# A change to a kernel

A Trainium2 kernel in raw Bass. Each change is traced through the code before it is run; then its result is given, and at the end why.

## The inputs

From the reference program:

~~~python
kernel_name = 'mk_adj_ffn_d1_adj_r2_e019e5'
_drawn_inputs = setup_inputs
def setup_inputs(seed: int=0):
    np.random.seed(seed)
    _w = jnp.asarray
    def _rec_inputs():
        import jax
        import jax.numpy as jnp
        _gk = jax.random.key(seed)
        x = -0.0005207 + 1.001 * jax.random.normal(jax.random.fold_in(_gk, 1), (8192, 128), jnp.float32)
        _a = jax.random.bernoulli(jax.random.fold_in(_gk, 2), 0.000488281, (8192, 8192))
        _a = jnp.logical_or(_a, jnp.swapaxes(_a, -1, -2))
        _a = jnp.logical_or(_a, jnp.eye(8192, dtype=bool))
        _af = _a.astype(jnp.float32)
        _af = _af * jax.random.uniform(jax.random.fold_in(_gk, 3), (8192, 8192), jnp.float32, 0.05, 1)
        adj = _af
        return (x, adj)
    x, adj = _rec_inputs()
    def _L0_gnn_setup():
        import jax, jax.numpy as jnp
        import numpy as np
        N = 4096
        F_IN = 128
        F_OUT = 128
        key = jax.random.key(seed)
        k1, k2, k3 = jax.random.split(key, 3)
        H = jax.random.normal(k1, (N, F_IN), dtype=jnp.float32)
        A_tilde = jax.random.uniform(k2, (N, N), dtype=jnp.float32)
        limit = np.sqrt(6.0 / (F_IN + F_OUT)).astype(np.float32)
        W = jax.random.uniform(k3, (F_IN, F_OUT), dtype=jnp.float32, minval=-limit, maxval=limit)
        return {'H': H, 'A_tilde': A_tilde, 'W': W}
    _L0_gnn_all = _L0_gnn_setup()
    _L0_gnn_in = {k: v for k, v in _L0_gnn_all.items() if k in ('W',)}
    del _L0_gnn_all
    def _L0_ffn_setup():
        import jax, jax.numpy as jnp
        import numpy as np
        B, K, D = (256, 16, 128)
        E = 32
        H = int(D * 0.25)
        key = jax.random.key(seed)
        ks = jax.random.split(key, 7)
        d_rs = D ** (-0.5)
        h_rs = H ** (-0.5)
        x = jax.random.normal(ks[0], (B, K, D), dtype=jnp.float32)
        router_w = jax.random.uniform(ks[1], (E, D), jnp.float32, -d_rs, d_rs)
        router_b = jax.random.uniform(ks[2], (E,), jnp.float32, -d_rs, d_rs)
        W1 = jax.random.uniform(ks[3], (E, D, H), jnp.float32, -h_rs, h_rs)
        b1 = jax.random.uniform(ks[4], (E, H), jnp.float32, -h_rs, h_rs)
        W2 = jax.random.uniform(ks[5], (E, H, D), jnp.float32, -d_rs, d_rs)
        b2 = jax.random.uniform(ks[6], (E, D), jnp.float32, -d_rs, d_rs)
        return {'x': x, 'router_w': router_w, 'router_b': router_b, 'W1': W1, 'b1': b1, 'W2': W2, 'b2': b2}
    _L0_ffn_all = _L0_ffn_setup()
    _L0_ffn_in = {k: v for k, v in _L0_ffn_all.items() if k in ('router_w', 'router_b', 'W1', 'b1', 'W2', 'b2')}
    del _L0_ffn_all
    return {'x': x, 'adj': adj, 'L0_gnn_W': _L0_gnn_in['W'], 'L0_ffn_router_w': _L0_ffn_in['router_w'], 'L0_ffn_router_b': _L0_ffn_in['router_b'], 'L0_ffn_W1': _L0_ffn_in['W1'], 'L0_ffn_b1': _L0_ffn_in['b1'], 'L0_ffn_W2': _L0_ffn_in['W2'], 'L0_ffn_b2': _L0_ffn_in['b2']}
def setup_inputs(seed=0):
    import zlib
    import numpy as np
    out = dict(_drawn_inputs(seed))
    spreads = {}
    factors = {'L0_ffn_b1': 4.286}
    for name, (base, spread) in spreads.items():
        noise = np.random.default_rng([zlib.crc32(name.encode()), seed]).standard_normal(out[name].shape)
        drawn = base * np.exp(spread * noise) if base else spread * noise
        out[name] = jnp.asarray(drawn.astype(out[name].dtype))
    for name, factor in factors.items():
        out[name] = (out[name] * factor).astype(out[name].dtype)
    return out
~~~

## The kernel

This version passes the check below. Parts that the changes do not touch are left out, as marked.

~~~python
from contextlib import ExitStack
import concourse.bass as bass
from concourse import mybir
def gnn_ffn_kernel(nc, x, adj, adj_t, pack, gnn_w, router_w, router_b, w1, b1, w2, b2, out):
    F32, BF16, U32, I32 = mybir.dt.float32, mybir.dt.bfloat16, mybir.dt.uint32, mybir.dt.int32
    ALU, ACT, AX = mybir.AluOpType, mybir.ActivationFunctionType, mybir.AxisListType
    N, D = x.shape
    E, _, HID = w1.shape
    P = 128
    SQ = 32
    A = B = P // SQ
    G = A * B
    ROWS = G * SQ
    STRIPS = N // ROWS
    TQ = 4
    QS = STRIPS // TQ
    HB = B // 2
    HG = G // 2
    HROWS = ROWS // 2
    CW = B * TQ * SQ
    KEEP = [5] + [4] * 4 + [3] * 4 + [2] * 7
    EC = P // HID
    SLICES = E // EC
    EPS = 1e-5
    RAW = 3
    SLOTS = 21
    SLOTS2 = 10
    BANKS1, BANKS2 = 6, 2
    LATE = 2
    NR = 14
    BLOCKS = NR * B
    TILES = BLOCKS + E - 1
    TG = 4
    GROUPS = -(-TILES // TG)
    PACKED = HID + D + 1
    WIDE = 2 * D + 1
    NOWHERE = 1 << 20
    def kept(s, t):
        return t <= s + KEEP[s]
    chunks1 = [(s, u, q) for s in range(STRIPS) for u in range(2) for q in reversed(range(QS))]
    order2 = [s for s in reversed(range(STRIPS)) if not kept(s, STRIPS - 1)]
    def pieces_of(n):
        s, u, q = chunks1[n]
        return [(s, u, t) for t in range(TQ * q, TQ * q + TQ) if kept(s, t)]
# ... lines 45 to 62 left out
    def ends(part):
        found = {}
        for i, s in part:
            found[s] = (found.get(s, (i,))[0], i)
        return found
# ... lines 68 to 73 left out
    before, n = {}, 0
    for s, u in halves:
        if u == 0:
            before[s] = n + max(0, len(left[s, u]) - LATE)
        n += len(left[s, u]) + len(column[s, u])
    slots = [("turned", k, N1 + len(phase2)) for k in range(SLOTS)]
# ... lines 80 to 90 left out
            loaded[k] += 1
            slot_use[p] = loaded[k]
    saved_1 = {s: s + 1 for s in range(STRIPS)}
    saved_2 = {s: STRIPS + 1 + i for i, s in enumerate(order2)}
    save_at = {}
    for s in range(STRIPS):
        save_at.setdefault(max(t for t in range(STRIPS) if kept(s, t)) + 1, []).append(s)
    ffn = [s for s in range(STRIPS) if s not in order2] + order2
    ready = [done_2[s] - 1 - N1 if s in order2 else 0 for s in ffn]
    end = len(phase2) - 1
    QUARTERS = 4
    steps_at = {}
    def step(i, *what):
        steps_at.setdefault(i, []).append(what)
    at = -8
    for n in range(NR):
        at = max(ready[n], at + 8)
        step(at, "message", n)
        step(at + 4, "flip", n)
        step(at + 5, "route", n)
        step(at + 7, "rank", n)
        step(at + (11 if n < NR - 1 else 10), "mark", n)
    PLACED = at + 10
    FIRST_GROUP = PLACED + 8
    for n in range(NR, STRIPS - 2):
        at = max(ready[n], PLACED + 1)
        step(at, "message", n)
        step(at + 4, "flip", n)
        step(at + 5, "route", n)
        step(at + 7, "choose", n)
        for c in range(QUARTERS):
            step(at + 8, "experts", n, c)
        step(at + 9, "emit", n)
        FIRST_GROUP = max(FIRST_GROUP, at + 10)
    for k in range(GROUPS + 2):
        step(min(end - 1, FIRST_GROUP + k), "group", k)
    m, n = STRIPS - 2, STRIPS - 1
    at = max(ready[m], FIRST_GROUP) + 1
    assert at + 7 < end
    step(at, "message", m)
    step(at + 4, "flip", m)
    step(at + 5, "route", m)
    step(at + 7, "choose", m)
    steps_at.setdefault(end, []).extend([
        ("experts", m, 0), ("message", n), ("experts", m, 1), ("flip", n), ("experts", m, 2),
        ("route", n), ("experts", m, 3), ("choose", n), ("emit", m)])
    for c in range(QUARTERS):
        steps_at[end] += [("experts", n, c)]
    steps_at[end] += [("emit", n)]
    TAIL = end + 1
    x_v = x.rearrange("(s p b) f -> s p b f", s=STRIPS, b=B)
    out_v = out.rearrange("(s p b) f -> s p b f", s=STRIPS, b=B)
    sorted_rows = nc.dram_tensor("sorted_rows", (GROUPS * TG * P, WIDE), F32, kind="Internal").ap()
    sorted_v = sorted_rows.rearrange("(g k p) f -> g p k f", k=TG, p=P)
    ctx = ExitStack()
    with ctx:
        def sb(name, shape, dt=F32):
            return ctx.enter_context(nc.sbuf_tensor(name, shape, dt))
        def sem(name):
            return ctx.enter_context(nc.semaphore(name))
        raw = sb("raw", [P, RAW, HG, CW])
        turned = sb("turned", [P, SLOTS, HB, ROWS])
        g = sb("g", [P, STRIPS, B, D])
        prod = sb("prod", [P, STRIPS, ROWS])
        rowscale = sb("rowscale", [P, STRIPS, B])
        root = sb("root", [P, B])
        part = sb("part", [P, 2, 2, HG, QS])
        pairs = sb("pairs", [P, HG, 2])
        part_q = sb("part_q", [P, HG])
        ident = sb("ident", [P, P])
        quads = sb("quads", [P, A, SQ])
        eps = sb("eps", [P, 1])
        w_sb = sb("w_sb", [P, D])
        rw_nat = sb("rw_nat", [E, D])
        rw_t = sb("rw_t", [P, E])
        rb = sb("rb", [P, E])
        b1_nat = sb("b1_nat", [SLICES, P])
# ... lines 168 to 177 left out
        def spare(k, at, size):
            return turned[:, SLOTS - 8 + k, :, :].rearrange("p b r -> p (b r)")[:, at:at + size]
# ... lines 180 to 183 left out
        def x1_of(n):
            return row_of(n)[:, :, D:2 * D] if n < NR else x1[:, n % 2, :, :]
        y = spare(6, 0, B * D).rearrange("p (b d) -> p b d", b=B)
        def y_of(n):
            return row_of(n)[:, :, 0:D] if n < NR else y
        hot_t = [spare(5, k * B * P // 2, B * P // 2).bitcast(BF16)[0:3 * E, :] for k in range(2)]
        logit, hit = (spare(4, B * P + k * B * E, B * E).rearrange("p (b e) -> p b e", b=B) for k in range(2))
        b2_sb, b2_rest = (spare(6, B * D + k * D, D)[0:3 * E, :] for k in range(2))
        b2_part = spare(6, B * D + 2 * D, 3 * D // 2).bitcast(BF16)[0:3 * E, :]\
# ... lines 193 to 200 left out
        def slot(p):
            kind, k, _ = slot_of[p]
            if place[p] >= N1:
                return turned[:, k, :, :]
            if kind == "turned":
                flat = turned[:, k, :, :].rearrange("p k r -> p (k r)")
            elif kind == "prod":
                flat = prod[:, k:k + 2, :].rearrange("p k r -> p (k r)")
            else:
                flat = g[:, k:k + 2, :, :].rearrange("p k b d -> p (k b d)")
            return flat.rearrange("p (b r) -> p b r", b=B)
        raw_flat = raw[:, :, :, :].rearrange("p k g c -> p (k g c)")
        cut = [0]
        def room(size):
            cut[0] += size
            assert cut[0] <= RAW * HG * CW
            return raw_flat[:, cut[0] - size:cut[0]]
        ROW_RING = 3
        row = [room(B * WIDE).rearrange("p (b f) -> p b f", b=B) for _ in range(ROW_RING)]
        def row_of(n):
            return row[n % ROW_RING]
        hid_r = [room(TG // 2 * P) for _ in range(2)]
        RING = 7
        WEIGHTS = RING * TG
        weights = [room(PACKED + 3)[:, 0:PACKED] for _ in range(WEIGHTS)]
        RES_RING = 7
        res = [room(TG * D) for _ in range(RES_RING)]
        TILE_RING = 5
# ... lines 229 to 232 left out
        turned_flat = turned[:, :, :, :].rearrange("p k b r -> p (k b r)")
        def room2(size):
            cut2[0] += size
            assert cut2[0] <= (SLOTS - 8) * HB * ROWS
            return turned_flat[:, cut2[0] - size:cut2[0]]
        y_t = [room2(B * P), spare(4, 0, B * P)]
        y_tile_t = [room2(TG * P) for _ in range(2)]
        onehot_r = [room2(B * E // 2).bitcast(BF16).rearrange("p (b e) -> p b e", b=B) for _ in range(2)]
        lower = room2(P // 2).bitcast(BF16)
        ones = room2(P // 2).bitcast(BF16)
        one = room2(E)
        steps = room2(TG)
        tile_row = room2(GROUPS * TG)
        opens_tile = room2(B * GROUPS * TG // 2).bitcast(BF16).rearrange("p (b k) -> p b k", b=B)
        expert_no = room2(B).bitcast(BF16)[:, 0:B]
        rank_row = room2(B)
        pos = room2(BLOCKS).bitcast(U32)
        run, upto = [room2(E) for _ in range(2)], [room2(E) for _ in range(2)]
        held, behind = room2(E), room2(E)
        over, more, base, jump, gap, start, change = (room2(E) for _ in range(7))
        wants = room2(E * TG).rearrange("p (e k) -> p e k", e=E)
        ranks, late = (spare(4, B * P + (2 + k) * B * E, B * E).rearrange("p (b e) -> p b e", b=B) for k in range(2))
        tile_expert = room2(GROUPS * TG).bitcast(I32)
        out_row = room2(GROUPS * TG).bitcast(U32)
        def bank(name, count):
            return ctx.enter_context(nc.psum_tensor(name, [P, count, 512], F32))
        singles = [bank(f"bank{i}", 1) for i in range(4)]
        two = bank("banks_two", 2)
        banks = [v[:, 0, :] for v in singles] + [two[:, i, :] for i in range(2)]
        banks += [bank(f"bank{i}", 1)[:, 0, :] for i in range(6, 8)]
        open_1, open_2 = banks[0:4] + banks[6:8], banks[0:2]
        pz = banks[4:6]
        po = banks[6]
        pm = banks[7]
        rt, rz, ro = banks[2], banks[3], banks[4:6]
        raw_in = [sem(f"raw_in{i}") for i in range(RAW)]
        raw_summed = sem("raw_summed")
        raw_by_act = sem("raw_by_act")
        piece_turned = sem("piece_turned")
        piece_used = sem("piece_used")
        piece_in = [sem(f"piece_in{i}") for i in range(SLOTS2)]
        prod_saved = sem("prod_saved")
        const_pool = sem("const_pool")
        const_dma = sem("const_dma")
        b2_in = sem("b2_in")
        experts_in = sem("experts_in")
        experts_set = sem("experts_set")
        const_turned = sem("const_turned")
        const_kept = sem("const_kept")
        x_in = [sem(f"x_in{i}") for i in range(2)]
        norm_var = sem("norm_var")
        norm_root = sem("norm_root")
        ln_ready = sem("ln_ready")
        sums_paired = sem("sums_paired")
        sums_part = sem("sums_part")
        sums_full = sem("sums_full")
        sums_root = sem("sums_root")
        g_ready = sem("g_ready")
        dve_chain = sem("dve_chain")
        b2_split = sem("b2_split")
        f_prod_w = sem("f_prod_w")
        f_msg = sem("f_msg")
        f_y = sem("f_y")
        f_y_turned = sem("f_y_turned")
        f_y_t = sem("f_y_t")
        f_logits = sem("f_logits")
        f_onehot = sem("f_onehot")
        f_hot_turned = sem("f_hot_turned")
        f_hot = sem("f_hot")
        f_z = sem("f_z")
        f_which_made = sem("f_which_made")
        f_which = sem("f_which")
        f_relu = sem("f_relu")
        f_hid = sem("f_hid")
        f_o_part = sem("f_o_part")
        f_res = sem("f_res")
        stored = sem("stored")
        sort_set = sem("sort_set")
        zeroed = sem("zeroed")
        f_rank_made = sem("f_rank_made")
        f_ranked = sem("f_ranked")
        f_placed = sem("f_placed")
        f_marked = sem("f_marked")
        f_tiles_counted = sem("f_tiles_counted")
        f_numbered = sem("f_numbered")
        f_tile_experts = sem("f_tile_experts")
        rows_sorted = [sem(f"rows_sorted{i}") for i in range(ROW_RING)]
        weights_in = [sem(f"weights_in{i}") for i in range(RING)]
        tile_in = [sem(f"tile_in{i}") for i in range(TILE_RING)]
        r_turned = sem("r_turned")
# ... lines 323 to 328 left out
        CONST_DMAS = 4
        CHUNK_IN = 16
        block = ctx.enter_context(nc.Block())
        @block.sync
        def _(sp):
# ... lines 334 to 341 left out
                sp.dma_start(raw[:, n % RAW, :, :], adj[s, u, q]).then_inc(raw_in[n % RAW], 16)
            def load_piece(p):
                s, t, h = p
                if slot_free[p] > 0:
                    sp.wait_ge(piece_used, slot_free[p])
                sp.dma_start(slot(p), adj_t[s, t, h]).then_inc(piece_in[slot_of[p][1]], 16)
            def load_weights(k):
                if k == 0:
                    sp.wait_ge(f_tile_experts, 1)
                if k >= RING:
                    sp.wait_ge(r_o, k - RING + 1)
                _, experts_of = nc.values_load_multi_w_load_instructions(
                    tile_expert[0:1, TG * k:TG * k + TG], engines=[mybir.EngineType.SP], min_val=0, max_val=E - 1)
                for j, e in enumerate(experts_of):
                    sp.dma_start(weights[(TG * k + j) % WEIGHTS],
                                 pack[:, j // 2][bass.ds(e, 1)].rearrange("o p f -> (o p) f"))\
                        .then_inc(weights_in[k % RING], 16)
            AHEAD = 6
            loads_at = {}
            for k in range(GROUPS):
                at = PLACED + 9 + 2 * k if k < RING else max(PLACED + 9 + 2 * RING, FIRST_GROUP + AHEAD + k - RING + 2)
                loads_at.setdefault(min(at, end), []).append(k)
            for i, p in enumerate(phase2):
                load_piece(p)
                for k in loads_at.get(i, []):
                    load_weights(k)
            for n in range(NR, STRIPS):
                sp.wait_ge(f_res, n - NR + 1)
                sp.dma_start(out_v[ffn[n]], x1[:, n % 2, :, :]).then_inc(stored, 16)
            sp.wait_ge(stored, 16 * (STRIPS - NR))
        @block.gpsimd
        def _(pool):
            pool.memset(ident[:, :], 0.0).then_inc(const_pool, 1)
            pool.memset(quads[:, :, :], 0.0).then_inc(const_pool, 1)
            pool.memset(eps[:, :], EPS).then_inc(const_pool, 1)
            pool.wait_ge(const_pool, 3)
            pool.affine_select(out=ident[:, :], in_=ident[:, :], compare_op=ALU.not_equal, fill=1.0, base=0,
                               pattern=[[-1, P]], channel_multiplier=1).then_inc(const_pool, 1)
            for a in range(A):
                pool.affine_select(out=quads[:, :, :], in_=quads[:, :, :], compare_op=ALU.not_equal, fill=1.0,
                                   base=-SQ * a, pattern=[[0, A], [-1, SQ]], channel_multiplier=1)\
                    .then_inc(const_pool, 1)
                pool.wait_ge(const_pool, 5 + a)
            def load_x(k, s):
                if 2 <= k < STRIPS + 2:
                    pool.wait_ge(g_ready, 2 * (k - 1))
                elif k >= 2:
                    pool.wait_ge(f_y, k - 1 - STRIPS)
                pool.dma_start(xs[:, k % 2, :, :], x_v[s]).then_inc(x_in[k % 2], 16)
            def add_quarters(s, u):
                n = chunks1.index((s, u, 0))
                pool.wait_ge(raw_by_act, act_upto[n])
                if summed_upto[n]:
                    pool.wait_ge(raw_summed, summed_upto[n])
                if s or u:
                    pool.wait_ge(sums_full, 2 * s + u)
                pool.tensor_tensor(pairs[:, :, :], part[:, s % 2, u, :, 0:2], part[:, s % 2, u, :, 2:4], ALU.add)\
                    .then_inc(sums_paired, 1)
                pool.wait_ge(sums_paired, 2 * s + u + 1)
                pool.tensor_tensor(part_q[:, :], pairs[:, :, 0], pairs[:, :, 1], ALU.add).then_inc(sums_part, 1)
# ... lines 402 to 404 left out
            FILL_FROM, FILL = 11, 5
            load_x(0, 0)
            for s in range(STRIPS):
# ... lines 408 to 411 left out
                if s >= FILL_FROM:
                    for k in range(FILL * (s - FILL_FROM), min(GROUPS, FILL * (s - FILL_FROM + 1))):
                        pool.dma_start(sorted_v[k], no_row[:, :].unsqueeze(1).broadcast_to((P, TG, WIDE)))\
                            .then_inc(zeroed, 16)
            assert FILL * (STRIPS - FILL_FROM) >= GROUPS
            load_x(STRIPS, ffn[0])
            pool.wait_ge(piece_used, N1)
# ... lines 419 to 422 left out
            pool.iota(count, pattern=[[0, B], [1, E]], base=-E, channel_multiplier=0,
                      allow_small_or_imprecise_dtypes=True).then_inc(experts_set, 1)
            pool.tensor_copy(ident_b, ident[:, :]).then_inc(experts_set, 1)
            pool.iota(which[0:E, 0:P], pattern=[[0, P]], base=0, channel_multiplier=1,
                      allow_small_or_imprecise_dtypes=True).then_inc(experts_set, 1)
# ... lines 428 to 475 left out
        def _(act):
            act.dma_start(w_sb[:, :], gnn_w).then_inc(const_dma, 16)
            act.dma_start(rw_nat[:, :], router_w).then_inc(const_dma, 16)
            act.dma_start(b1_nat[:, :], b1.rearrange("(c e) h -> c (e h)", e=EC)).then_inc(const_dma, 16)
            act.dma_start(rb[:, :], router_b.rearrange("(o e) -> o e", o=1).broadcast_to((P, E)))\
                .then_inc(const_dma, 16)
            act.wait_ge(const_pool, 3)
            def norm_root_(k):
                act.wait_ge(norm_var, k + 1)
                if k >= 2:
                    act.wait_ge(ln_ready if k <= STRIPS else f_y,
                                k - 1 if k <= STRIPS else k - 1 - STRIPS)
                nc.scalar.activation(rstd[:, k % 2, :], mv[:, :, 1], ACT.Sqrt, bias=eps[:, 0:1])\
                    .then_inc(norm_root, 1)
            def save(s):
                act.wait_ge(piece_used, done_1[s])
                nc.scalar.activation(prod[:, s, :], open_1[s % BANKS1][:, :], ACT.Copy).then_inc(prod_saved, 1)
            def sums_root_(s, u):
                act.wait_ge(sums_full, 2 * s + u + 1)
                for a in range(A):
                    ins = nc.scalar.activation(root[SQ * a:SQ * a + SQ, HB * u:HB * u + HB],
                                               pz[0][SQ * a:SQ * a + SQ, 0:HG].rearrange("p (b a) -> p a b", a=A)[:, a, :],
                                               ACT.Sqrt)
                ins.then_inc(sums_root, 1)
            k = 0
            for n, (s, u, q) in enumerate(chunks1):
                act.wait_ge(raw_in[n % RAW], CHUNK_IN * (n // RAW + 1))
                if q == QS - 1 and s >= 2:
                    act.wait_ge(sums_full, 2 * (s - 2) + u + 1)
                for i in range(act_groups[n]):
                    if k >= 2:
                        act.wait_ge(raw_by_act, k - 1)
                    nc.scalar.activation(discard[:, k % 2, :], raw[:, n % RAW, i, :], ACT.Copy,
                                         accum_out=part[:, s % 2, u, i, q:q + 1])\
                        .then_inc(raw_by_act, 1)
# ... lines 511 to 517 left out
                if n == 2:
                    act.wait_ge(const_turned, 1)
                    nc.scalar.activation(rw_t[:, :], pm[:, 0:E], ACT.Copy)
                    nc.scalar.activation(b1_t[:, :], pm[:, E:E + SLICES], ACT.Copy).then_inc(const_kept, 1)
                for r in save_at.get(s, []):
                    if (u, q) == ((0, 1) if r + BANKS1 == s else (1, QS - 1)):
                        save(r)
            sums_root_(STRIPS - 1, 1)
            for r in save_at[STRIPS]:
                save(r)
            def message(n):
                s = ffn[n]
                act.wait_ge(f_prod_w, n + 1)
                if ROW_RING <= n < NR:
                    act.wait_ge(rows_sorted[n % ROW_RING], 16 * B * (n // ROW_RING))
                if n >= NR + 2:
                    act.wait_ge(stored, 16 * (n - NR - 1))
                for b in range(B):
                    ins = nc.scalar.activation(x1_of(n)[:, b, :], pm[:, b * D:b * D + D], ACT.Relu,
                                               scale=rowscale[:, s, b:b + 1])
                ins.then_inc(f_msg, 1)
                norm_root_(STRIPS + n)
            def flip(n):
                act.wait_ge(f_y_turned, n + 1)
                nc.scalar.activation(y_t[n % 2], pm[:, :], ACT.Copy).then_inc(f_y_t, 1)
            def choose(n):
                act.wait_ge(f_hot_turned, n - NR + 1)
                nc.scalar.activation(hot_t[n % 2], pm[0:3 * E, :], ACT.Copy).then_inc(f_hot, 1)
            def group(k):
                if k == 0:
                    for i in range(ROW_RING):
                        act.wait_ge(rows_sorted[i], 16 * B * len(range(i, NR, ROW_RING)))
                    for i in range(TILE_RING):
                        act.dma_start(tile[i], sorted_v[i]).then_inc(tile_in[i], 16)
                if 0 <= k - 1 < GROUPS:
                    act.wait_ge(r_z, k)
                    if k == 1:
                        act.wait_ge(f_tile_experts, 1)
                    if k - 1 >= 2:
                        act.wait_ge(r_o, k - 2)
                    for j in range(TG):
                        w = weights[(TG * (k - 1) + j) % WEIGHTS]
                        at, c = P // 2 * (j // 2), P * (j % 2)
                        ins = nc.scalar.activation(hid_r[(k - 1) % 2][at:at + HID, c:c + P], rz[at:at + HID, c:c + P],
                                                   ACT.Relu, bias=w[at:at + HID, HID + D:PACKED])
                    ins.then_inc(r_hid, 1)
                if TILE_RING <= k + 3 < GROUPS:
                    act.wait_ge(r_res, k + 3 - TILE_RING + 1)
                    act.dma_start(tile[(k + 3) % TILE_RING], sorted_v[k + 3]).then_inc(tile_in[(k + 3) % TILE_RING], 16)
            def experts(n, quarter):
                if quarter == 0:
                    act.wait_ge(f_which_made, n - NR + 1)
                    if n > NR:
                        act.wait_ge(f_hid, SLICES * (n - NR))
                    nc.scalar.activation(which, pm[:, :], ACT.Copy).then_inc(f_which, 1)
                for c in range(2 * quarter, 2 * quarter + 2):
                    k = SLICES * (n - NR) + c
                    act.wait_ge(f_z, k + 1)
                    if k >= 3:
                        act.wait_ge(f_o_part, k - 2)
                    nc.scalar.activation(hid[k % 3], pz[(c + 1) % 2][:, :], ACT.Relu, bias=b1_t[:, c:c + 1])\
                        .then_inc(f_relu, 1)
            for i in range(TAIL):
                for what, *n in steps_at.get(i, []):
                    if what == "message":
                        message(*n)
                    elif what == "flip":
                        flip(*n)
                    elif what == "choose":
                        choose(*n)
                    elif what == "experts":
                        experts(*n)
                    elif what == "group":
                        group(*n)
        @block.vector
        def _(dve):
            links = [0]
            def chain(ins):
                links[0] += 1
                ins.then_inc(dve_chain, 1)
                dve.wait_ge(dve_chain, links[0])
            def layer_norm(k, src, dst, done):
                for b in range(B):
                    ins = nc.vector.bn_stats(stats[:, b, :], src[:, b, :])
                chain(ins)
                for b in range(B):
                    ins = nc.vector.bn_aggr(mv[:, b, :], stats[:, b, :])
                ins.then_inc(norm_var, 1)
                dve.wait_ge(norm_root, k + 1)
# ... lines 607 to 611 left out
            def norm_x(s):
                dve.wait_ge(x_in[s % 2], 16 * (s // 2 + 1))
                layer_norm(s, xs[:, s % 2, :, :], xs[:, s % 2, :, :], ln_ready)
            def turn(n, pieces):
                for p in pieces:
                    if slot_free[p] > 0:
                        dve.wait_ge(piece_used, slot_free[p])
                    src = raw[:, n % RAW, :, :].rearrange("p g (b t c) -> p g b t c", b=B, t=TQ)
                    dst = slot(p).rearrange("p b (g r) -> p g b r", r=SQ)
                    nc.vector.transpose(dst, src[:, :, :, p[2] % TQ, :]).then_inc(piece_turned, 1)
            def finish_sums(s, u):
                mine = slice(HB * u, HB * u + HB)
                dve.wait_ge(sums_root, 2 * s + u + 1)
                chain(nc.vector.reciprocal(rowscale[:, s, mine], root[:, mine]))
                dve.wait_ge(ln_ready, s + 1)
                nc.vector.tensor_tensor(g[:, s, mine, :], xs[:, s % 2, mine, :],
                                        rowscale[:, s, mine].unsqueeze(2).broadcast_to((P, HB, D)),
                                        ALU.mult).then_inc(g_ready, 1)
            def split_b2():
                dve.wait_ge(b2_in, 16 * 3)
                chain(nc.vector.tensor_copy(b2_part[:, 0, :], b2_sb[:, :]))
                chain(nc.vector.tensor_tensor(b2_rest[:, :], b2_sb[:, :], b2_part[:, 0, :], ALU.subtract))
                chain(nc.vector.tensor_copy(b2_part[:, 1, :], b2_rest[:, :]))
                chain(nc.vector.tensor_tensor(b2_rest[:, :], b2_rest[:, :], b2_part[:, 1, :], ALU.subtract))
                chain(nc.vector.tensor_copy(b2_part[:, 2, :], b2_rest[:, :]))
                for k in range(3):
                    ins = nc.vector.tensor_copy(b2_sum[E * k:E * k + E, :], b2_part[E * k:E * k + E, k, :])
                ins.then_inc(b2_split, 1)
# ... lines 640 to 653 left out
            def merge(s):
                dve.wait_ge(piece_used, done_2[s])
                dve.wait_ge(prod_saved, STRIPS)
                nc.vector.tensor_tensor(prod[:, s, :], open_2[s % BANKS2][:, :], prod[:, s, :], ALU.add)\
                    .then_inc(prod_saved, 1)
            def message(n):
                k = STRIPS + n
                dve.wait_ge(x_in[k % 2], 16 * (k // 2 + 1))
                dve.wait_ge(f_msg, n + 1)
                chain(nc.vector.tensor_tensor(x1_of(n), xs[:, k % 2, :, :], x1_of(n), ALU.add))
                if n > NR:
                    dve.wait_ge(f_y_turned, n)
                layer_norm(k, x1_of(n), y_of(n), f_y)
            def route(n):
                def wide(v):
                    return v.unsqueeze(2).broadcast_to((P, B, E))
                if n == 0:
                    dve.wait_ge(experts_set, 4 + EC)
                    dve.wait_ge(sort_set, 11)
                dve.wait_ge(f_logits, n + 1)
                chain(nc.vector.tensor_tensor(logit[:, :, :], pm[:, 0:B * E].rearrange("p (b e) -> p b e", b=B),
                                              rb[:, :].unsqueeze(1).broadcast_to((P, B, E)), ALU.add))
                chain(nc.vector.tensor_reduce(best[:, :], logit[:, :, :], AX.X, ALU.max))
                chain(nc.vector.tensor_tensor(hit[:, :, :], logit[:, :, :], wide(best[:, :]), ALU.is_equal))
                chain(nc.vector.tensor_tensor(hit[:, :, :], hit[:, :, :], count[:, :, :], ALU.mult))
                chain(nc.vector.tensor_reduce(first[:, :], hit[:, :, :], AX.X, ALU.min))
                if n < NR:
                    nc.vector.tensor_tensor(onehot_r[n % 2], count[:, :, :], wide(first[:, :]), ALU.is_equal)\
                        .then_inc(f_onehot, 1)
                    return
                if n > NR:
                    dve.wait_ge(f_hot_turned, n - NR)
                nc.vector.tensor_tensor(onehot, count[:, :, :].unsqueeze(2).broadcast_to((P, B, 3, E)),
                                        first[:, :].unsqueeze(2).unsqueeze(3).broadcast_to((P, B, 3, E)),
                                        ALU.is_equal)\
                    .then_inc(f_onehot, 1)
            def rank(n):
                def wide(v):
                    return v.unsqueeze(1).broadcast_to((P, B, E))
                in_strip = rt[:, 0:B * E].rearrange("p (b e) -> p b e", b=B)
                before, now = run[n % 2], run[(n + 1) % 2]
# ... lines 695 to 701 left out
                chain(nc.vector.tensor_reduce(more, wants, AX.X, ALU.add))
                chain(nc.vector.tensor_tensor_scan(upto[n % 2], one, more, 0.0 if n == 0 else upto[(n + 1) % 2][:, E - 1:E],
                                                   ALU.mult, ALU.add))
                chain(nc.vector.tensor_tensor(base, upto[n % 2], more, ALU.subtract))
# ... lines 706 to 724 left out
                chain(nc.vector.tensor_tensor(behind, behind, change, ALU.add))
            def mark(n):
                if n == 0:
                    for k in range(2):
                        for at in (0, P // 2):
                            nc.vector.memset(hid_r[k][at + HID:at + HID + 1, :], 1.0)
                if n == NR - 1:
                    dve.wait_ge(f_tiles_counted, NR)
                    nc.vector.tensor_copy(tile_expert[0:1, :], rz[0:1, 0:GROUPS * TG]).then_inc(f_tile_experts, 1)
            def group(k):
# ... lines 735 to 739 left out
                if k >= 2:
# ... lines 741 to 746 left out
                    nc.vector.scalar_tensor_tensor(res[k % RES_RING].rearrange("p (v c f) -> p v c f", v=2, c=2),
                                                   two[:, :, 0:2 * D].rearrange("p v (c f) -> p v c f", c=2), 0.0,
                                                   tile[k % TILE_RING][:, :, D:2 * D]
                                                   .rearrange("p (v c) f -> p v c f", v=2), ALU.max, ALU.add)\
                        .then_inc(r_res, 1)
            def experts(n, quarter):
                dve.wait_ge(f_which, n - NR + 1)
                for c in range(2 * quarter, 2 * quarter + 2):
                    k = SLICES * (n - NR) + c
                    dve.wait_ge(f_relu, k + 1)
                    nc.vector.scalar_tensor_tensor(hid[k % 3], which, member[:, c:c + 1], hid[k % 3],
                                                   ALU.is_equal, ALU.mult).then_inc(f_hid, 1)
            def emit(n):
                dve.wait_ge(f_o_part, SLICES * (n - NR + 1))
                nc.vector.scalar_tensor_tensor(x1[:, n % 2, :, :], po[:, :].rearrange("p (b f) -> p b f", b=B), 0.0,
                                               x1[:, n % 2, :, :], ALU.max, ALU.add).then_inc(f_res, 1)
            for i in range(TAIL):
                if i == 3:
                    split_b2()
                if i < len(phase2) and N1 + i in closes:
                    merge(phase2[i][0])
                for what, *n in steps_at.get(i, []):
                    if what == "message":
                        message(*n)
                    elif what == "route":
                        route(*n)
                    elif what == "experts":
                        experts(*n)
                    elif what == "emit":
                        emit(*n)
                    elif what == "rank":
                        rank(*n)
                    elif what == "mark":
                        mark(*n)
                    elif what == "group":
                        group(*n)
        @block.tensor
        def _(pe):
            pe.wait_ge(const_pool, 8)
            pe.wait_ge(const_dma, 16 * CONST_DMAS)
            nc.tensor.transpose(pm[:, 0:E], rw_nat[:, :], ident[0:E, 0:E])
            nc.tensor.transpose(pm[:, E:E + SLICES], b1_nat[:, :], ident[0:SLICES, 0:SLICES])\
                .then_inc(const_turned, 1)
            def multiply_1(i):
                p, cols = phase1[i]
# ... lines 792 to 799 left out
                for b in groups:
                    ins = nc.tensor.matmul(bank[:, HROWS * u:HROWS * u + HROWS], g[:, t, b, :], slot(p)[:, b, :],
                                           start=(b == groups[0] and i in opens),
                                           stop=(b == groups[-1] and i in closes), skip_group_check=True)
                ins.then_inc(piece_used, 1)
            def multiply(p):
                s, t, h = p
                i = place[p]
                pe.wait_ge(piece_in[slot_of[p][1]], 16 * slot_use[p])
                bank = open_2[s % BANKS2]
                if i in opens:
                    earlier = [saved_2[r] for r in order2 if r % BANKS2 == s % BANKS2 and r > s]
                    pe.wait_ge(prod_saved, max(earlier, default=STRIPS))
                for b in range(HB):
                    ins = nc.tensor.matmul(bank[:, :], g[:, t, HB * h + b, :], slot(p)[:, b, :],
                                           start=(b == 0 and i in opens), stop=(b == HB - 1 and i in closes))
                ins.then_inc(piece_used, 1)
            def sum_quads(s, u):
                pe.wait_ge(sums_part, 2 * s + u + 1)
                if s or u:
                    pe.wait_ge(sums_root, 2 * s + u)
                nc.tensor.matmul(pz[0][:, 0:HG], quads[:, :, :], part_q[:, :], start=True, stop=True)\
                    .then_inc(sums_full, 1)
            i = 0
            for s, u in halves:
                for k in range(len(left[s, u])):
                    if k == max(0, len(left[s, u]) - LATE):
                        sum_quads(s, u)
                    multiply_1(i)
# ... lines 829 to 833 left out
                    multiply_1(i)
                    i += 1
            def message(n):
                s = ffn[n]
                pe.wait_ge(prod_saved, saved_2.get(s, STRIPS))
                if n > NR:
                    pe.wait_ge(f_which, n - NR)
                for b in range(B):
                    ins = nc.tensor.matmul(pm[:, b * D:b * D + D], prod[:, s, b * P:b * P + P], w_sb[:, :],
                                           start=True, stop=True)
                ins.then_inc(f_prod_w, 1)
            def flip(n):
                pe.wait_ge(f_y, n + 1)
                pe.wait_ge(f_msg, n + 1)
                for b in range(B):
                    ins = nc.tensor.transpose(pm[:, b * P:b * P + P], y_of(n)[:, b, :], ident[:, :])
                ins.then_inc(f_y_turned, 1)
            def route(n):
                pe.wait_ge(f_y_t, n + 1)
                for b in range(B):
                    ins = nc.tensor.matmul(pm[:, b * E:b * E + E], y_t[n % 2][:, b * P:b * P + P], rw_t[:, :],
                                           start=True, stop=True)
                ins.then_inc(f_logits, 1)
            def choose(n):
                pe.wait_ge(f_onehot, n + 1)
                for b in range(B):
                    ins = nc.tensor.matmul(pm[0:3 * E, b * P:b * P + P], onehot[:, b, :, :], ident_b,
                                           start=True, stop=True)
                ins.then_inc(f_hot_turned, 1)
            def rank(n):
                pe.wait_ge(f_onehot, n + 1)
                if n > 0:
                    pe.wait_ge(f_ranked, n)
                hot = onehot_r[n % 2]
                nc.tensor.matmul(rt[:, 0:B * E], lower, hot, start=True, stop=False, skip_group_check=True)
                for b in range(B - 1):
                    nc.tensor.matmul(rt[:, E * (b + 1):B * E], ones,
                                     hot[:, b, :].unsqueeze(1).broadcast_to((P, B - 1 - b, E)),
                                     start=False, stop=False, skip_group_check=True)
                for b in range(B):
                    ins = nc.tensor.matmul(rt[:, B * E:B * E + E], ones, hot[:, b, :],
                                           start=False, stop=(b == B - 1), skip_group_check=True)
                ins.then_inc(f_rank_made, 1)
            def mark(n):
                pe.wait_ge(f_marked, n + 1)
                for b in range(B):
                    ins = nc.tensor.matmul(rz[0:1, 0:GROUPS * TG], expert_no[:, b:b + 1], opens_tile[:, b, :],
                                           start=(n == 0 and b == 0), stop=(n == NR - 1 and b == B - 1))
                ins.then_inc(f_tiles_counted, 1)
            def group(k):
                def weights_of(k, j):
                    return weights[(TG * k + j) % WEIGHTS]
                if k < GROUPS:
# ... lines 887 to 889 left out
                    for j in range(TG):
                        ins = nc.tensor.transpose(rt[:, P * j:P * j + P], tile[k % TILE_RING][:, j, 0:D], ident[:, :])
                    ins.then_inc(r_turned, 1)
                if 0 <= k - 1 < GROUPS:
                    k1 = k - 1
                    pe.wait_ge(weights_in[k1 % RING], 16 * TG * (k1 // RING + 1))
                    pe.wait_ge(r_t, k1 + 1)
                    if k1 >= 1:
                        pe.wait_ge(r_hid, k1)
                    for j in (0, 2, 1, 3):
                        at, c = P // 2 * (j // 2), P * (j % 2)
                        ins = nc.tensor.matmul(rz[at:at + HID, c:c + P], weights_of(k1, j)[:, 0:HID],
                                               y_tile_t[k1 % 2][:, P * j:P * j + P], start=True, stop=True)
                    ins.then_inc(r_z, 1)
                if 0 <= k - 2 < GROUPS:
# ... lines 905 to 910 left out
                    for j in (0, 2, 1, 3):
                        at, c = P // 2 * (j // 2), j % 2
                        ins = nc.tensor.matmul(ro[j // 2][:, D * c:D * c + D],
                                               hid_r[k2 % 2][at:at + HID + 1, P * c:P * c + P],
                                               weights_of(k2, j)[at:at + HID + 1, HID:HID + D], start=True, stop=True)
                    ins.then_inc(r_o, 1)
            def experts(n, quarter):
                def hidden(c):
                    k = SLICES * (n - NR) + c
                    if k == 0:
                        pe.wait_ge(experts_in, 32)
                    if k >= 2:
                        pe.wait_ge(f_relu, k - 1)
                    if n == STRIPS - 2 and c < 2:
                        pe.wait_ge(r_res, GROUPS)
                    bank = pz[(c + 1) % 2]
                    nc.tensor.matmul(bank[:, :], w1_sb[:, EC * c:EC * c + EC, :], y_t[n % 2],
                                     start=True, stop=True).then_inc(f_z, 1)
                def output(c):
                    k = SLICES * (n - NR) + c
                    if c == 0:
                        if n == NR:
                            pe.wait_ge(b2_split, 1)
                        else:
                            pe.wait_ge(f_res, n - NR)
                        for b in range(B):
                            nc.tensor.matmul(po[:, b * D:b * D + D], hot_t[n % 2][:, b * P:b * P + P], b2_sum[:, :],
                                             start=(b == 0), stop=False, skip_group_check=True)
                    pe.wait_ge(f_hid, k + 1)
                    for b in range(B):
                        ins = nc.tensor.matmul(po[:, b * D:b * D + D], hid[k % 3][:, b * P:b * P + P], w2_sb[:, c, :],
                                               start=False, stop=(c == SLICES - 1 and b == B - 1),
                                               skip_group_check=True)
                    ins.then_inc(f_o_part, 1)
                if quarter == 0:
                    if n == NR:
                        pe.wait_ge(experts_set, 4 + EC)
                    pe.wait_ge(f_hot, n - NR + 1)
                    nc.tensor.matmul(pm[:, :], number, hot_t[n % 2][0:E, :], start=True, stop=True)\
                        .then_inc(f_which_made, 1)
                for c in range(2 * quarter, 2 * quarter + 2):
                    hidden(c)
                    if c > 1:
                        output(c - 2)
                if quarter == QUARTERS - 1:
                    output(SLICES - 2)
                    output(SLICES - 1)
            for i in range(TAIL):
                if i < len(phase2):
                    multiply(phase2[i])
                for what, *n in steps_at.get(i, []):
                    if what == "message":
                        message(*n)
                    elif what == "flip":
                        flip(*n)
                    elif what == "route":
                        route(*n)
                    elif what == "choose":
                        choose(*n)
                    elif what == "experts":
                        experts(*n)
                    elif what == "rank":
                        rank(*n)
                    elif what == "mark":
                        mark(*n)
                    elif what == "group":
                        group(*n)
_INS = ["x", "adj", "L0_gnn_W", "L0_ffn_router_w", "L0_ffn_router_b", "L0_ffn_W1", "L0_ffn_b1", "L0_ffn_W2",
        "L0_ffn_b2"]
def kernel(**inputs):
    import numpy as np
    import concourse.bacc as bacc
    from concourse.bass_utils import run_bass_kernel_spmd
    nc = bacc.Bacc("TRN2", target_bir_lowering=False, num_devices=1)
    laid = {name: np.ascontiguousarray(inputs[name]) for name in _INS}
    adj = laid.pop("adj")
    first = adj.reshape(16, 4, 32, 2, 2, 4, 4, 4, 32, 4).transpose(0, 3, 5, 7, 2, 4, 1, 9, 6, 8)
    again = adj.reshape(16, 128, 4, 16, 128, 2, 2).transpose(0, 3, 5, 4, 6, 2, 1)
# ... lines 989 to 992 left out
        at = 64 * half
# ... lines 994 to 999 left out
    for name in ["x", "adj", "adj_t", "pack"] + _INS[2:]:
        a = laid[name]
        arrays[f"in_{name}"] = a
        args.append(nc.dram_tensor(f"in_{name}", a.shape, mybir.dt.from_np(a.dtype), kind="ExternalInput").ap())
    shape = arrays["in_x"].shape
    args.append(nc.dram_tensor("out_0", shape, mybir.dt.float32, kind="ExternalOutput").ap())
# ... lines 1006 to 1009 left out
~~~

## The check

Each version is built for the chip and then run in the instruction-level simulator with its race detector on. The run must end, and the outputs must be finite and agree with the reference within bounds. A version can fail by a data race, a semaphore race, a deadlock, NaN or inf, wrong values, a read of memory that it has not written, or a refusal by the build. The simulator fills memory that was never written with NaN and refuses most reads of bytes that still belong to an earlier tile.

## Change 1, to the kernel above

~~~diff
--- before.py
+++ after.py
@@ -108,32 +108,35 @@
         step(at, "message", n)
         step(at + 4, "flip", n)
         step(at + 5, "route", n)
-        step(at + 7, "rank", n)
-        step(at + (11 if n < NR - 1 else 10), "mark", n)
-    PLACED = at + 10
-    FIRST_GROUP = PLACED + 8
+        step(at + 6, "logits", n)
+        step(at + 8, "rank", n)
+        step(at + (12 if n < NR - 1 else 11), "mark", n)
+    PLACED = at + 11
+    FIRST_GROUP = PLACED + 7
     for n in range(NR, STRIPS - 2):
         at = max(ready[n], PLACED + 1)
         step(at, "message", n)
         step(at + 4, "flip", n)
         step(at + 5, "route", n)
-        step(at + 7, "choose", n)
+        step(at + 6, "logits", n)
+        step(at + 8, "choose", n)
         for c in range(QUARTERS):
-            step(at + 8, "experts", n, c)
-        step(at + 9, "emit", n)
-        FIRST_GROUP = max(FIRST_GROUP, at + 10)
+            step(at + 9, "experts", n, c)
+        step(at + 10, "emit", n)
+        FIRST_GROUP = max(FIRST_GROUP, at + 11)
     for k in range(GROUPS + 2):
         step(min(end - 1, FIRST_GROUP + k), "group", k)
     m, n = STRIPS - 2, STRIPS - 1
     at = max(ready[m], FIRST_GROUP) + 1
-    assert at + 7 < end
+    assert at + 8 < end
     step(at, "message", m)
     step(at + 4, "flip", m)
     step(at + 5, "route", m)
-    step(at + 7, "choose", m)
+    step(at + 6, "logits", m)
+    step(at + 8, "choose", m)
     steps_at.setdefault(end, []).extend([
         ("experts", m, 0), ("message", n), ("experts", m, 1), ("flip", n), ("experts", m, 2),
-        ("route", n), ("experts", m, 3), ("choose", n), ("emit", m)])
+        ("route", n), ("experts", m, 3), ("logits", n), ("choose", n), ("emit", m)])
     for c in range(QUARTERS):
         steps_at[end] += [("experts", n, c)]
     steps_at[end] += [("emit", n)]
@@ -254,6 +257,7 @@
         ranks, late = (spare(4, B * P + (2 + k) * B * E, B * E).rearrange("p (b e) -> p b e", b=B) for k in range(2))
         tile_expert = room2(GROUPS * TG).bitcast(I32)
         out_row = room2(GROUPS * TG).bitcast(U32)
+        scores = room2(P)
         def bank(name, count):
             return ctx.enter_context(nc.psum_tensor(name, [P, count, 512], F32))
         singles = [bank(f"bank{i}", 1) for i in range(4)]
@@ -295,6 +299,8 @@
         f_y = sem("f_y")
         f_y_turned = sem("f_y_turned")
         f_y_t = sem("f_y_t")
+        f_scores = sem("f_scores")
+        f_scores_kept = sem("f_scores_kept")
         f_logits = sem("f_logits")
         f_onehot = sem("f_onehot")
         f_hot_turned = sem("f_hot_turned")
@@ -359,7 +365,7 @@
             AHEAD = 6
             loads_at = {}
             for k in range(GROUPS):
-                at = PLACED + 9 + 2 * k if k < RING else max(PLACED + 9 + 2 * RING, FIRST_GROUP + AHEAD + k - RING + 2)
+                at = PLACED + 8 + 2 * k if k < RING else max(PLACED + 8 + 2 * RING, FIRST_GROUP + AHEAD + k - RING + 2)
                 loads_at.setdefault(min(at, end), []).append(k)
             for i, p in enumerate(phase2):
                 load_piece(p)
@@ -540,6 +546,9 @@
             def flip(n):
                 act.wait_ge(f_y_turned, n + 1)
                 nc.scalar.activation(y_t[n % 2], pm[:, :], ACT.Copy).then_inc(f_y_t, 1)
+            def logits(n):
+                act.wait_ge(f_scores, n + 1)
+                nc.scalar.activation(scores, pm[:, 0:P], ACT.Copy).then_inc(f_scores_kept, 1)
             def choose(n):
                 act.wait_ge(f_hot_turned, n - NR + 1)
                 nc.scalar.activation(hot_t[n % 2], pm[0:3 * E, :], ACT.Copy).then_inc(f_hot, 1)
@@ -583,6 +592,8 @@
                         message(*n)
                     elif what == "flip":
                         flip(*n)
+                    elif what == "logits":
+                        logits(*n)
                     elif what == "choose":
                         choose(*n)
                     elif what == "experts":
@@ -671,7 +682,7 @@
                     dve.wait_ge(experts_set, 4 + EC)
                     dve.wait_ge(sort_set, 11)
                 dve.wait_ge(f_logits, n + 1)
-                chain(nc.vector.tensor_tensor(logit[:, :, :], pm[:, 0:B * E].rearrange("p (b e) -> p b e", b=B),
+                chain(nc.vector.tensor_tensor(logit[:, :, :], pm[:, P:P + B * E].rearrange("p (b e) -> p b e", b=B),
                                               rb[:, :].unsqueeze(1).broadcast_to((P, B, E)), ALU.add))
                 chain(nc.vector.tensor_reduce(best[:, :], logit[:, :, :], AX.X, ALU.max))
                 chain(nc.vector.tensor_tensor(hit[:, :, :], logit[:, :, :], wide(best[:, :]), ALU.is_equal))
@@ -768,7 +779,7 @@
                 for what, *n in steps_at.get(i, []):
                     if what == "message":
                         message(*n)
-                    elif what == "route":
+                    elif what == "logits":
                         route(*n)
                     elif what == "experts":
                         experts(*n)
@@ -851,9 +862,12 @@
             def route(n):
                 pe.wait_ge(f_y_t, n + 1)
                 for b in range(B):
-                    ins = nc.tensor.matmul(pm[:, b * E:b * E + E], y_t[n % 2][:, b * P:b * P + P], rw_t[:, :],
+                    ins = nc.tensor.matmul(pm[E * b:E * b + E, 0:P], rw_t[:, :], y_t[n % 2][:, b * P:b * P + P],
                                            start=True, stop=True)
-                ins.then_inc(f_logits, 1)
+                ins.then_inc(f_scores, 1)
+            def logits(n):
+                pe.wait_ge(f_scores_kept, n + 1)
+                nc.tensor.transpose(pm[:, P:P + B * E], scores, ident[:, :]).then_inc(f_logits, 1)
             def choose(n):
                 pe.wait_ge(f_onehot, n + 1)
                 for b in range(B):
@@ -965,6 +979,8 @@
                         flip(*n)
                     elif what == "route":
                         route(*n)
+                    elif what == "logits":
+                        logits(*n)
                     elif what == "choose":
                         choose(*n)
                     elif what == "experts":
~~~

### Trace

1. The diff in order.
   - Schedule: a step "logits" at at+6; rank or choose moves from +7 to +8; mark to +12 (last +11); PLACED to at+11; FIRST_GROUP to PLACED+7; experts and emit move by one; the assert and the final list at `end` are altered.
   - `scores = room2(P)`: 128 fp32 columns of `turned_flat`.
   - Two semaphores, `f_scores` and `f_scores_kept`.
   - SP: `loads_at` uses PLACED+8.
   - ACT: `logits` copies `pm[:, 0:P]` to `scores`.
   - DVE: `route` now reads `pm[:, P:P + B * E]` and is dispatched at "logits".
   - PE: `route` has operands swapped and writes `pm[E*b:E*b+E, 0:P]`; new `logits` transposes `scores`; dispatch added.

2. Schedule numbers. KEEP leaves strips 12 down to 0 in order2. Their two-half piece counts are 2, 4, 6, 8, 8, 10, 12, 14, 14, 16, 18, 20, 20, in total 152 if every unkept (s, t) has two halves, so end = 151. ffn is 13, 14, 15, 12, ..., 0. `at` runs 0, 8, 16, ..., 96 for n = 12, and max(111, 104) = 111 for n = 13. PLACED = 122 and FIRST_GROUP = 129; before they were 121 and 129. STRIPS - 2 = 14 = NR, so the middle loop is empty. For m = 14, ready is 131 and at = 132; at+8 = 140 < 151, so the assert holds. Weight loads start at 130 + 2k in both versions and later at max(144, k+130), also unchanged.

3. Order inside a step. rank(0) falls at 8, the step of message(1). Does rank still come first? It is appended while n = 0 is handled, so all queues take rank(0) and then message(1). mark(0) at 12 precedes flip(1) at 12, as it did by time at 11. For n = 12, rank is at 104 and mark at 108, both before 111. For n = 13, rank is at 119 and mark at 122. Rank-to-mark distances stay 4 and 3. The relative order of rank, message, mark and flip is the one from before.

4. Algebra and shapes. The new matmul has stationary `rw_t` [128, 32] and moving `y_t` block [128, 128]; the result is [32, 128], the logits of block b by row. The four blocks lie at partitions 0, 32, 64, 96, columns 0:128, fp32, 512 bytes of bank 7. The transpose gives `pm[p, 128 + 32b + e] = scores[32b + e, p]`, and DVE views 128:256 as (b e). That is the former [p, b, e]. The bias and argmax are unchanged. The contraction is still over the same 128 features.

5. Legality of output at partition 96. The Trainium skill's TensorE page allows output starts 0/32/64/96 as column tiles, with M = 32 output on `32j:32j+32`. The row side starts at 0 with all 128 rows, so no two different row tiles meet in one bank. Each start=True clears its own quadrant of the bank only, and the four outputs sit in four quadrants. Nothing accumulates. The fp32 transpose has an SBUF input, the 128x128 fp32 `ident`, and a PSUM output; ACT copies PSUM to SBUF in fp32. All are legal on their engines.

6. Space and aliasing of `scores`. The room2 sizes before it: 512 + 1024 + 128 + 64 + 64 + 32 + 4 + 88 + 176 + 4 + 4 + 56 + 128 + 64 + 224 + 128 + 88 + 88 = 2876. So `scores` takes 2876:3004, counted from where the cursor starts (its initial line is left out). The assert bound is 13 * 1024 = 13312. Can a phase-2 piece land there? A slot is 1024 columns, so 3004 is still inside the slot that 2876 already occupied. The choice lines are left out, but the growth enters no new slot.

7. First write of `scores`. The slot under `scores` held phase-1 pieces read by PE matmuls. ACT writes after `act.wait_ge(f_scores, 1)`, raised by a PE matmul issued after all of phase 1; matmuls complete in program order. The DVE transposes that filled those pieces are behind PE's reads. ACT writes all 128 columns on all partitions, and `pm[:, 0:P]` has all four quadrants written, so the transpose meets no unwritten byte.

8. Reuse of `scores`, a single buffer. ACT's copy n = 1 waits for f_scores 2. That increment sits on route(1), behind transpose(0) in PE order; moreover route(1) needs f_y_t 2, which follows y of n = 1, which DVE makes only after it has seen f_logits 1. The earlier read is finished, for n = 15 as well.

9. The pm bank. PE's flip fills pm and ACT copies it to y_t; route waits f_y_t. ACT reads columns 0:128 after f_scores; PE's transpose writes columns 128:256 of the same bank. Could these collide? `pe.wait_ge(f_scores_kept, n + 1)` comes first, so ACT's read has ended. DVE reads after f_logits. Who writes pm next? For n < NR it is PE message(n+1), after rank(n) whose first line is `pe.wait_ge(f_onehot, n + 1)`; DVE's onehot follows its chained pm read. For n = 14 and 15, choose has the same wait. For n = 13, rank(13) at 119 precedes message(14) at 132.

10. The list at `end`. PE: experts(14,0), message(15), experts(14,1), flip, experts(14,2), route(15), experts(14,3), logits(15), choose(15). Only experts quarter 0 touches pm, so pm survives from route to logits. DVE now runs experts(14,3) before its route(15). PE experts(14,3) needs f_hid up to 8, which DVE gives before it waits for f_logits. ACT experts(14,3) precedes its logits, and needs f_z and f_o_part from PE experts(14,3), which sits ahead of PE's wait on f_scores_kept. No cycle arises. DVE's emit(14) comes before experts(15, ...), and PE's `f_res` wait for n = 15 is met.

11. Cross-engine waits at the other steps. At step 6 PE does multiply, then waits ACT; ACT needs only route at step 5. DVE merges at each step precede its wait for f_logits, and PE's opening pieces need only merges of earlier steps. At 138 the group call comes before logits on every queue: ACT group(9) needs r_z 9 and r_res 8, from PE and DVE group(9), both ahead of their logits entries. The new semaphores have one producer each and rise by 1. The pool lines around f_placed are left out, as are parts of rank and group; their call order is unchanged by step 3.

12. `onehot_r[n % 2]`: DVE writes n = 2 at step 22, after PE rank(0) at 8, which DVE's rank(0) awaited unless in left-out lines; PE's f_logits 3 also lies behind rank(0) on the queue. This closes.

13. Weighing. No fault follows from the printed lines. The riskiest new access is PE's transpose into pm beside ACT's read of the same bank, closed by `pe.wait_ge(f_scores_kept, n + 1)`. The remaining doubt is the output at partition 96, which the Trainium skill allows, and the unseen slot lines. The forecast is that the version passes.

Verdict before the run: it passes the check (chance of passing: 85 in 100).

### Result

The version passed the check. It also gave the right result on a Trainium2 chip.

## Why change 1 passed

A near version deadlocked:

~~~text
DeadlockException: Deadlock detected!
simulate(): machine quiescent with 21 timeline(s) still parked — deadlock:
  Core 0: PE waits for ACT, ACT waits for DVE, DVE waits for PE.
  Core 0: PE is stuck at I-11491 (Matmult, kernel.py:870): f_scores_kept (Sem143) is 14 and must be >= 15. ACT I-5551 (Activation, kernel.py:551) would add 1, but comes 1 instruction after I-5549, where ACT is stuck; 1 more instruction would add to it.
~~~

From that version to this one:

~~~diff
--- before.py
+++ after.py
@@ -780,5 +780,5 @@
                     if what == "message":
                         message(*n)
-                    elif what == "route":
+                    elif what == "logits":
                         route(*n)
                     elif what == "experts":
~~~

The easiest break is where DVE consumes the logits. `f_logits` is now raised by PE's transpose one step after `route`, and that transpose needs ACT's copy. The line `elif what == "logits":` before DVE's `route(*n)` puts the wait in the same step as its producer.

The near version kept `"route"` there. For n = 14, route is at step 137 and logits at 138, while group(8) and group(9) stand first in those steps. DVE then waits at 137 for `f_logits` 15. ACT in group(9) waits for `r_res` 8 (`k + 3 - TILE_RING + 1`), likely at I-5549, and DVE would raise it only in its own group(9). PE waits on `f_scores_kept`, "14 and must be >= 15", which ACT's I-5551 just behind would supply. That is the printed cycle PE, ACT, DVE.

The calls for n = 0 to 13 got through because no group call stands between their route and logits steps. With the right label DVE runs group(9) first, so ACT reaches its copy. The deciding rule comes from the code: each queue runs in order, so a wait must not precede work that its own producer needs. The message confirms it.

The trace in hindsight. The forecast was right. Step 11 decided it: group(9) at 138 precedes logits on every queue, and ACT there needs `r_z` 9 and `r_res` 8. Step 10 did the same for the list at `end`. Recounted: end = 151, PLACED = 122, FIRST_GROUP = 129, at = 132 for n = 14, and 2876 columns before `scores`. Step 6 rested on left-out lines for the start of the cursor and the choice of phase-2 slots; step 11 inferred DVE's `r_res` count from a partly left-out group. The pass settles those doubts for the checker, and the chip run gave the right result with the output at partition 96.

To carry over. When a step is split so that a semaphore is raised one schedule step later, check that every engine waiting on it moves too, and look for calls between the old and new step that the producer's chain needs from the waiting engine.
